# A change to a kernel

A Trainium2 kernel in raw Bass. Each change is traced through the code before it is run; then its result is given, and at the end why.

## The inputs

The reference program's inputs, by name, type and shape:

~~~text
L0_attn_u: float32 [2, 4096, 256]
L0_attn_pre_norm_w: float32 [256]
L0_attn_in_proj_w: float32 [768, 256]
L0_attn_short_w: float32 [768, 1, 3]
L0_attn_short_b: float32 [768]
L0_attn_log_poles: float32 [256, 16, 1]
L0_attn_residues: float32 [256, 16]
L0_attn_D_skip: float32 [256]
L0_attn_out_proj_w: float32 [256, 256]
L0_attn_post_norm_w: float32 [256]
L0_attn_l1_w: float32 [672, 256]
L0_attn_l2_w: float32 [672, 256]
L0_attn_l3_w: float32 [256, 672]
L0_ffn_W1: float32 [1024, 256]
L0_ffn_b1: float32 [1024]
L0_ffn_W2: float32 [256, 1024]
L0_ffn_b2: float32 [256]
L0_ffn_scale: float32 []
~~~

## The kernel

This version passes the check below. Parts that the changes do not touch are left out, as marked.

~~~python
from contextlib import ExitStack
import concourse.bass as bass
from concourse import mybir
ALU = mybir.AluOpType
ACT = mybir.ActivationFunctionType
F32 = mybir.dt.float32
F32R = mybir.dt.float32r
P = 128
B, L, D = 2, 4096, 256
TOKENS = B * L
KB = D // P
STATES = 16
TAPS = 3
ZB = 3 * D // P
# ... lines 15 to 18 left out
FULL, REST = FF // P, FF % P
FB = FULL + 1
H = 1024
HB = H // P
EPS_LN, EPS_RMS = 1e-5, 1e-6
TA = 512
CA = TA // P
UA = TOKENS // TA
# ... lines 27 to 30 left out
QUAD = 4
TOEPS_EARLY = 2
TC = 256
CC = TC // P
UC = TOKENS // TC
UCB = UC // B
LORA = 4
def valid(n, units):
    return 0 <= n < units
def wait(eng, sem, value):
    if value > 0:
        eng.wait_ge(sem, value)
# ... lines 43 to 49 left out
def build(nc, x, pre_w, in_w, short_w, short_b, lp_chan, lp_group, lp_flat, res_chan, res_group,
          d_skip, out_w, post_w, l1_w, l2_w, l3_w, w1, b1, w2, b2, scale, out):
    x2_dram = nc.dram_tensor("x2_scratch", (P, KB, TOKENS), F32, kind="Internal").ap()
    taps_dram = nc.dram_tensor("taps_scratch", (D, 2 * CH), F32, kind="Internal").ap()
    toep_dram = nc.dram_tensor("toep_scratch", (GROUPS - TOEPS_EARLY, P, GC, CH), F32, kind="Internal").ap()
    lora_dram = nc.dram_tensor("lora_scratch", (4 * LORA, D), F32, kind="Internal").ap()
    with ExitStack() as whole:
        def sb(ctx, name, shape, dt=F32):
            return ctx.enter_context(nc.sbuf_tensor(name, shape, dt))
        def ps(ctx, name, shape):
            return ctx.enter_context(nc.psum_tensor(name, shape, F32))
        def sem(ctx, name):
            return ctx.enter_context(nc.semaphore(name))
        ident = sb(whole, "ident", [P, P])
        neg_half = sb(whole, "neg_half", [P, 2, CA])
# ... lines 65 to 73 left out
        wout = [sb(whole, f"wout_{s}", [P, KB, D], F32R) for s in "hl"]
        wl1 = [sb(whole, f"wl1_{s}", [P, KB, FULL * P], F32R) for s in "hl"]
        wl2 = [sb(whole, f"wl2_{s}", [P, KB, FULL * P], F32R) for s in "hl"]
        wrest = [sb(whole, f"wrest_{s}", [P, KB, 2 * REST], F32R) for s in "hl"]
        wl3 = [sb(whole, f"wl3_{s}", [P, FULL, D], F32R) for s in "hl"]
        wstack = sb(whole, "wstack", [3 * REST, D], F32R)
        with ExitStack() as early:
# ... lines 81 to 86 left out
            own = sb(early, "own", [P, 2, KB * B, BC])
            own_high = sb(early, "own_high", [P, 2, KB * B, BC])
            later = sb(early, "later", [P, 2, KB * B, BC])
            x2_out = [sem(early, f"x2_out{i}") for i in range(2)]
# ... lines 91 to 95 left out
            phase_a(nc, whole, sb, ps, sem, locals())
            phase_b(nc, sb, ps, sem, locals())
        phase_c(nc, sb, ps, sem, locals())
def phase_a(nc, whole, sb, ps, sem, v):
    ident, neg_half, seq = v["ident"], v["neg_half"], v["seq"]
    norm_scale, norm_shift = v["norm_scale"], v["norm_shift"]
    x2_dram, taps_dram = v["x2_dram"], v["taps_dram"]
# ... lines 103 to 109 stand in the diff
        win = sb(ctx, "win", [P, KB, 3 * D])
        win_r = [win_high, sb(ctx, "win_l", [P, KB, 3 * D], F32R)]
        pre = sb(ctx, "pre", [P, KB])
        sw = sb(ctx, "sw", [P, ZB, TAPS])
        sbias = sb(ctx, "sbias", [P, ZB])
        lpc = sb(ctx, "lpc", [P, KB, STATES])
        rc = sb(ctx, "rc", [P, KB, STATES])
        dsk = sb(ctx, "dsk", [P, KB])
        back = sb(ctx, "back", [P, CH])
# ... lines 119 to 125 stand in the diff
        apart = sb(ctx, "apart", [P, CA])
        apart2 = sb(ctx, "apart2", [P, CA])
        spread_sum = sb(ctx, "spread_sum", [P, CA])
# ... lines 129 to 159 stand in the diff
            if n is None:
                return range(FIRST_POWERS)
            if not 0 <= n <= LAST_POWERS:
                return range(0)
            at = FIRST_POWERS + 2 * (2 * n + i // 3)
            return range(at, min(at + 2, KB * STATES))
        def matrices_at(u):
            steps_left, count = UA - LAST_POWERS - 3, GROUPS - TOEPS_EARLY
            i = u - LAST_POWERS - 3
            return range(TOEPS_EARLY + i * count // steps_left, TOEPS_EARLY + (i + 1) * count // steps_left)
# ... lines 170 to 176 stand in the diff
            def load_rows(u):
                if u >= XBUFS:
                    sp.wait_ge(S["zn_done"], rows_done(u - XBUFS))
                    sp.wait_ge(S["zn_first"], ROWS_HERE)
                sp.dma_start(xa[:, u % XBUFS], x_rows[u]).then_inc(x_in[u % XBUFS], 16)
            load_rows(0)
            for k in range(KB):
                sp.dma_start(win[:, k], v["in_w"][k * P:(k + 1) * P]).then_inc(win_in[k], 16)
            load_rows(1)
            for dst, src in ((sw, v["short_w"]), (sbias, v["short_b"]), (dsk, v["d_skip"])):
                sp.dma_start(dst[:], src).then_inc(small_in, 16)
            for u in range(2, XBUFS + 1):
                load_rows(u)
            for u in range(UA):
                if u + XBUFS + 1 < UA:
                    load_rows(u + XBUFS + 1)
# ... lines 193 to 201 left out
                if u > LAST_POWERS + 2:
                    for g in matrices_at(u):
                        sp.dma_start(v["toep_dram"][g - TOEPS_EARLY], toeplitz_rows(taps_dram, g)
                                     ).then_inc(v["toep_written"], 16)
                if u == LAST_POWERS + 1:
                    sp.wait_ge(S["taps_ready"], KB + 1)
                    sp.dma_start(taps_dram.rearrange("(p k) t -> p k t", k=KB), taps[:]
# ... lines 209 to 222 stand in the diff
            nc.gpsimd.affine_select(ident[:], ident[:], [[-1, P]], ALU.is_equal, 0.0, base=0,
                                    channel_multiplier=1).then_inc(S["consts"], 1)
            def scan_consts():
                own, own_high, later = v["own"], v["own_high"], v["later"]
                nc.gpsimd.iota(v["to_end"][:], [[0, 1]], base=CH - 1, channel_multiplier=-1,
                               allow_small_or_imprecise_dtypes=True).then_inc(v["bconst"], 1)
                nc.gpsimd.iota(v["ahead"][:], [[-1, CH]], base=CH, channel_multiplier=0,
# ... lines 230 to 237 left out
                for t, base in zip(rows, (0, -P // 2)):
                    nc.gpsimd.affine_select(t, t, [[-pair_rows, 2], [-STATES, KB], [0, B * BC]], ALU.is_ge, 0.0,
                                            base=base, channel_multiplier=1).then_inc(v["bconst"], 1)
                pool.wait_ge(v["bconst"], 8)
                for t, base in zip(rows, (0, P // 2)):
                    nc.gpsimd.affine_select(t, t, [[pair_rows, 2], [STATES, KB], [0, B * BC]], ALU.is_ge, 0.0,
# ... lines 244 to 246 left out
                nc.gpsimd.tensor_tensor(own[:], own[:], own_high[:], ALU.add).then_inc(v["bconst"], 1)
                pool.wait_ge(v["bconst"], 11)
                nc.gpsimd.memset(own[:, :, :, BC - 1:], 0.0).then_inc(v["bconst"], 1)
            def row_scales(u):
                cols = slice(u * CA, (u + 1) * CA)
                even, odd = stats[:, u % 2, :, 1:3], stats[:, u % 2, :, 4:6]
                done = CHAIN * u
                pool.wait_ge(S["bn_done"], CA * (u + 1))
                nc.gpsimd.tensor_tensor(apart[:], stats[:, u % 2, :, 1], stats[:, u % 2, :, 4], ALU.subtract
                                        ).then_inc(S["chain"], 1)
                nc.gpsimd.tensor_tensor(both[:], even, odd, ALU.add).then_inc(S["chain"], 1)
                pool.wait_ge(S["chain"], done + 1)
                nc.gpsimd.tensor_scalar(apart[:], apart[:], (D / 4.0) ** 0.5, None, ALU.mult
                                        ).then_inc(S["chain"], 1)
                pool.wait_ge(S["chain"], done + 2)
                nc.gpsimd.tensor_scalar(minus[:], both[:, :, 0], -0.5, None, ALU.mult).then_inc(S["chain"], 1)
                pool.wait_ge(S["chain"], done + 3)
                nc.gpsimd.tensor_tensor(apart2[:], apart[:], apart[:], ALU.mult).then_inc(S["chain"], 1)
                pool.wait_ge(S["chain"], done + 5)
                nc.gpsimd.tensor_tensor(spread_sum[:], apart2[:], both[:, :, 1], ALU.add
                                        ).then_inc(S["chain"], 1)
                pool.wait_ge(S["chain"], done + 6)
                nc.gpsimd.tensor_scalar(arg[:, 0], spread_sum[:], 1.0 / D, EPS_LN, ALU.mult, ALU.add
                                        ).then_inc(S["chain"], 1)
                nc.gpsimd.tensor_scalar(arg[:, 1], spread_sum[:], (1.0 + EPS_RMS) / D, EPS_RMS * EPS_LN,
                                        ALU.mult, ALU.add).then_inc(S["chain"], 1)
                pool.wait_ge(S["chain"], done + 8)
                nc.gpsimd.tensor_tensor(norm_scale[:, :, cols], arg[:], neg_half[:], ALU.pow
                                        ).then_inc(S["chain"], 1)
                pool.wait_ge(S["chain"], done + 9)
# ... lines 277 to 305 stand in the diff
            act.dma_start(lpc[:], v["lp_chan"]).then_inc(lpc_in, 16)
            act.dma_start(rc[:], v["res_chan"]).then_inc(rc_in, 16)
            act.dma_start(pre[:], v["pre_w"]).then_inc(pre_in, 16)
            act.wait_ge(S["consts"], 2)
            nc.scalar.activation(warm[:], neg_half[:, 0, 0:1], ACT.Exp)
            act.wait_ge(lpc_in, 16)
            def powers(steps):
                for i in steps:
                    wait(act, S["tap_sum"], i - POWERS + 1)
                    s, kb = divmod(i, KB)
                    nc.scalar.activation(pole_pow[:, i % POWERS], back[:], ACT.Exp,
                                         scale=lpc[:, kb, s:s + 1]).then_inc(S["tap_exp"], 1)
            def norm_rows(u, chunks):
                act.wait_ge(x_in[u % XBUFS], 16 * (u // XBUFS + 1))
                act.wait_ge(S["root_done"], 2 * u + 1)
                wait(act, S["zt_done"], KB * (u - 1))
                for c in chunks:
                    col = u * CA + c
                    nc.scalar.activation(zn[:, u % 2, c], xa[:, u % XBUFS, c], ACT.Identity,
                                         scale=norm_scale[:, 1, col:col + 1],
                                         bias=norm_shift[:, 1, col:col + 1]).then_inc(S["zn_done"], 1)
# ... lines 327 to 351 stand in the diff
                act.wait_ge(win_in[k], 16)
                nc.scalar.activation(win_r[0][:, k], win[:, k], ACT.Copy, scale=pre[:, k:k + 1]
                                     ).then_inc(S["win_high_done"], 1)
            powers(powers_at(None)[8:])
            norm_rows(0, range(CA - ROWS_HERE))
            for b in range(KB):
                turned_high(0, b)
            norm_rows(1, range(CA))
            act.wait_ge(small_in, 16 * 3)
            for n in range(UA + 2):
                for i in range(ZB):
                    if valid(n, UA):
                        first_tap(n, i)
                    if i in (0, 3) and valid(n + 1, UA):
                        turned_high(n + 1, i // 3)
                    if i in (1, 3) and valid(n - 1, UA):
                        gate_rows(n - 1, i // 2)
                    if i >= 2 and valid(n + 2, UA):
# ... lines 370 to 372 left out
                if n == LAST_POWERS + 3:
                    act.wait_ge(v["poles_in"], 48)
                    act.wait_ge(v["bconst"], 2)
                    nc.scalar.activation(v["collect_first"][:], v["lpb_first"][:, 0:QUAD * P], ACT.Exp,
                                         scale=v["to_end"][:, 0:1]).then_inc(v["collect_early"], 1)
        @block.vector
        def _(dve):
            nc.vector.memset(taps[:], 0.0).then_inc(S["taps_ready"], 1)
            def measure(u, c):
                if c == 0:
                    dve.wait_ge(x_in[u % XBUFS], 16 * (u // XBUFS + 1))
                    wait(dve, S["chain"], CHAIN * (u - 2) + 2)
                nc.vector.bn_stats(stats[:, u % 2, c], xa[:, u % XBUFS, c]).then_inc(S["bn_done"], 1)
            def long_taps(steps):
                dve.wait_ge(S["taps_ready"], 1)
                for i in steps:
# ... lines 389 to 391 left out
                    nc.vector.scalar_tensor_tensor(taps[:, kb, 0:CH], pole_pow[:, i % POWERS],
                                                   rc[:, kb, s:s + 1], taps[:, kb, 0:CH],
                                                   ALU.mult, ALU.add).then_inc(S["tap_sum"], 1)
            def skip_tap():
                dve.wait_ge(S["tap_sum"], KB * STATES)
                for k in range(KB):
                    nc.vector.tensor_tensor(taps[:, k, CH - 1:CH], taps[:, k, CH - 1:CH],
# ... lines 399 to 411 stand in the diff
            for c in range(CA):
                measure(0, c)
            dve.wait_ge(rc_in, 16)
            long_taps(powers_at(None)[:8])
            for c in range(CA):
                measure(1, c)
            dve.wait_ge(S["root_done"], 1)
            for c in range(CA - ROWS_HERE, CA):
                norm_here(c)
            dve.wait_ge(pre_in, 16)
            for k in range(KB):
                dve.wait_ge(S["win_high_done"], k + 1)
                nc.vector.scalar_tensor_tensor(win_r[1][:, k], win[:, k], pre[:, k:k + 1],
                                               win_r[0][:, k].bitcast(F32), ALU.mult, ALU.subtract
                                               ).then_inc(S["win_low_done"], 1)
            for b in range(KB):
                turned_low(0, b)
            long_taps(powers_at(None)[8:])
            for c in range(CA):
                measure(2, c)
            dve.wait_ge(small_in, 16 * 3)
            for n in range(UA + 2):
# ... lines 434 to 441 stand in the diff
                            turned_low(n + 1, i // 3)
                    elif valid(n + 3, UA):
# ... lines 444 to 450 stand in the diff
                    skip_tap()
        @block.tensor
        def _(pe):
            pe.wait_ge(S["consts"], 6)
            def turn_rows(u, b):
                pe.wait_ge(S["zn_done"], rows_done(u))
                pe.wait_ge(S["zn_first"], ROWS_HERE)
                if u > 0:
                    pe.wait_ge(S["zl_done"], KB * u + b)
                for c in range(CA):
                    mm = nc.tensor.transpose(turned_bank(u, b)[:, c * P:(c + 1) * P], zn[:, u % 2, c, b * P:(b + 1) * P], ident[:])
# ... lines 462 to 494 stand in the diff
            pe.wait_ge(S["chain"], CHAIN - 1)
            keep_running(spare, 15)
            pe.wait_ge(S["root_done"], 1)
            keep_running(spare, 3)
            for c in range(ROWS_HERE):
                pe.wait_ge(S["zn_first"], c + 1)
                keep_running(spare, 3)
            pe.wait_ge(S["zn_done"], 1)
            keep_running(spare, 3)
            for n in steps():
                for i in range(ZB):
                    if n == i == 0:
                        keep_running(spare, 4)
                        for b in range(KB):
                            pe.wait_ge(S["zh_done"], b + 1)
                            keep_running(spare, 4)
                    if valid(n, UA):
                        project(n, i)
                    if i == 0 and valid(n + 1, UA):
                        turn_rows(n + 1, 0)
                    if i == 2 and n == UA:
                        pe.wait_ge(S["zl_done"], KB * UA)
                        keep_running(last_spare, 11)
                    if i == 2 and valid(n - 1, UA):
                        turn_gated(n - 1, 1)
                    if i == 2 and n == UA:
                        keep_running(last_spare, 13)
                    if i == 3 and valid(n + 1, UA):
                        turn_rows(n + 1, 1)
                    if i == 4 and valid(n, UA):
                        turn_gated(n, 0)
def phase_b(nc, sb, ps, sem, v):
# ... lines 527 to 529 left out
    TOEPS, HALF = 8, P // 2
    PAIRS = GC // KB
    SEAM = GROUPS - 4
    with ExitStack() as ctx:
# ... lines 534 to 537 left out
        decay = sb(ctx, "decay", [P, 2, 2 * KB * B * BC])
# ... lines 539 to 543 left out
        ps_s = [ps(ctx, f"ps_s{i}", [P, KB * COLS]) for i in range(2)]
        ps_y = [ps(ctx, f"ps_y{i}", [P, 2, 512]) for i in range(2)]
# ... lines 546 to 561 left out
        def gather_first(eng, k, c, pairs, done):
            row = k * COLS + c
            eng.dma_start(v["yin"][pairs, k, c * CH:(c + 1) * CH],
                          seq[row:row + 1, pairs].rearrange("p i k c -> p i (k c)")).then_inc(done, 16)
        def pairs_of(g):
            return slice(g * PAIRS, (g + 1) * PAIRS)
        block = ctx.enter_context(nc.Block())
        @block.sync
        def _(sp):
# ... lines 571 to 581 left out
            for i in range(2):
                sp.wait_ge(v["x2_out"][i], 16 * UA // 2)
            sp.dma_start(v["x2s"][:], v["x2_dram"][:, :, 0:TC]).then_inc(v["x2_in"], 16)
            sp.wait_ge(y_done, SEAM)
            for c in range(CC):
                gather_first(sp, 0, c, slice(0, SEAM * PAIRS), v["y_first"][0])
            sp.wait_ge(y_done, GROUPS)
            for c in range(CC):
                gather_first(sp, 0, c, slice(SEAM * PAIRS, P), v["y_first"][1])
            sp.wait_ge(v["x2_in"], 16)
        @block.gpsimd
        def _(pool):
# ... lines 594 to 608 left out
            for k, (dst, at) in enumerate(((v["wl2"], 0), (v["wl1"], REST))):
                pool.wait_ge(raw_in[k], 16)
                for kk in range(KB):
                    nc.gpsimd.tensor_scalar(raw[:, k, kk], raw[:, k, kk], post[:, kk:kk + 1], 1.0,
                                            ALU.mult, ALU.mult).then_inc(split, 1)
# ... lines 614 to 617 left out
                for piece, (high, low) in parts:
                    nc.gpsimd.tensor_copy(high, piece).then_inc(split, 1)
# ... lines 620 to 629 left out
            for k, (stage, high, low) in enumerate(((raw_out, wout[0][:], wout[1][:]),
# ... lines 631 to 634 left out
                nc.gpsimd.tensor_copy(high, stage).then_inc(split, 1)
                count += 1
                pool.wait_ge(split, count)
                nc.gpsimd.tensor_tensor(low, stage, high.bitcast(F32), ALU.subtract).then_inc(split, 1)
# ... lines 639 to 657 left out
        def _(act):
            act.wait_ge(poles_in, 48)
            act.wait_ge(bconst, BCONSTS)
            def gather(q):
                wait(act, s_mm, QUAD * (q - 1))
                first = q * QUAD
# ... lines 664 to 670 left out
            def powers(g):
                wait(act, scan_done, g - 1)
                nc.scalar.activation(decay[:, g % 2], later[:].rearrange("p a c j -> p (a c j)"), ACT.Copy,
                                     scale=pole_chunk[:, g:g + 1]).then_inc(decay_done, 1)
# ... lines 675 to 677 left out
            def take(g):
                act.wait_ge(y_mm, g + 1)
                nc.scalar.activation(seq[:, pairs_of(g)].rearrange("p (r a) k c -> p r (a k c)", r=2),
                                     ps_y[g % 2][:, :, 0:2 * P], ACT.Copy).then_inc(y_done, 1)
            nc.scalar.activation(pole_chunk[:], lpg[:], ACT.Exp, scale=float(CH)).then_inc(pole_done, 1)
# ... lines 683 to 698 left out
        def _(dve):
# ... lines 700 to 704 left out
            for g in range(GROUPS):
# ... lines 706 to 708 left out
                nc.vector.scalar_tensor_tensor(inflow[:, g % 2, :, 1:], ends, rg[:, g:g + 1],
                                               own[:].rearrange("p a c j -> p a (c j)")[:, :, 0:KB * COLS - 1],
                                               ALU.mult, ALU.mult).then_inc(inflow_done, 1)
# ... lines 712 to 714 left out
                nc.vector.tensor_tensor_scan(state[:, g % 2].rearrange("p a c -> p (a c)"), decay[:, g % 2],
                                             inflow[:, g % 2].rearrange("p a c -> p (a c)"), 0.0,
                                             ALU.mult, ALU.add).then_inc(scan_done, 1)
        @block.tensor
        def _(pe):
            def states_of(g):
# ... lines 721 to 725 left out
                for j in range(PAIRS):
                    at = (g % QUAD) * P + j * 2 * STATES
                    weights = v["collect_first"] if g < QUAD else collect[:, g // QUAD % 2]
                    mm = nc.tensor.matmul(ps_s[g % 2][j * 2 * STATES:(j + 1) * 2 * STATES],
# ... lines 730 to 732 left out
                mm.then_inc(s_mm, 1)
# ... lines 734 to 736 left out
            for g in range(GROUPS):
# ... lines 738 to 746 left out
                for j in range(PAIRS):
                    for k in range(KB):
                        mm = nc.tensor.matmul(out_of(g, j)[k * HALF:(k + 1) * HALF],
                                              seq[:, g * PAIRS + j, k], matrix[:, KB * j + k],
                                              start=(j % 2 == 0), stop=False, skip_group_check=True)
                mm.then_inc(toep_mm, 1)
                pe.wait_ge(spread_done, g + 1)
                pe.wait_ge(scan_done, g + 1)
                for a in range(2):
                    for r in range(2):
                        rows = slice(r * HALF, (r + 1) * HALF)
                        mm = nc.tensor.matmul(out_of(g, 2 * r + a), state[rows, g % 2, a], spread[rows, g % 2],
                                              start=False, stop=(a == 1), skip_group_check=True)
                mm.then_inc(y_mm, 1)
            for _ in range(18):
                nc.tensor.transpose(ps_s[0][:], v["ident"][:], v["ident"][:])
def phase_c(nc, sb, ps, sem, v):
    ident, neg_half, seq = v["ident"], v["neg_half"], v["seq"]
# ... lines 765 to 767 left out
    x2_dram, lora_dram, yin = v["x2_dram"], v["lora_dram"], v["yin"]
# ... lines 769 to 779 left out
    with ExitStack() as ctx:
# ... lines 781 to 793 left out
        yt = [sb(ctx, f"yt_{s}", [P, KB, TC], F32R) for s in "hl"]
        yrow = sb(ctx, "yrow", [P, 2, CC, D])
        rows = sb(ctx, "rows", [P, CC, D])
        zt = [sb(ctx, f"mt_{s}", [P, KB, TC], F32R) for s in "hl"]
        xt = [sb(ctx, f"xt_{s}", [P, KB, TC], F32R) for s in "hl"]
        gate = sb(ctx, "gate", [P, 2, TC])
        prod = sb(ctx, "prod", [P, 2, TC])
        pt = [sb(ctx, f"pt_{s}", [P, FULL, TC], F32R) for s in "hl"]
# ... lines 802 to 804 left out
        ht = [sb(ctx, f"ht_{s}", [P, HB, TC], F32R) for s in "hl"]
# ... lines 806 to 815 left out
        sums = sb(ctx, "sums", [P, CC])
        mark_act = sb(ctx, "mark_act", [P, 1])
        ps_t = ps(ctx, "ps_rt", [P, KB, TC])
# ... lines 819 to 829 left out
        S = {n: sem(ctx, "c_" + n) for n in names.split()}
# ... lines 831 to 856 left out
        def _(sp):
# ... lines 858 to 876 left out
            for n in steps():
                w = n - OUT_AT
                made, first = batch_of_rows(n), batch_of_weights(n)
                if first is not None:
                    sp.wait_ge(S["weight_add"], ADDS * first + ADDS // 2)
# ... lines 882 to 888 left out
                if valid(n + 2, UC):
# ... lines 890 to 892 left out
                    sp.dma_start(x2s[:], x2_dram[:, :, (n + 2) * TC:(n + 3) * TC]).then_inc(S["x2_in"], 16)
# ... lines 894 to 907 left out
                    sp.dma_start(scale_s[:], bass.AP(v["scale"].tensor, 0, [[0, P], [1, 1]])
                                 ).then_inc(S["consts_in"], 16)
# ... lines 910 to 916 left out
        def _(pool):
            def inverse_root(var, to, done, n):
                pool.wait_ge(S[var], n + 1)
                nc.gpsimd.tensor_tensor(sc[:, to], sc[:, to], neg_half[:, 0, 0:CC], ALU.pow
                                        ).then_inc(S[done], 1)
# ... lines 922 to 946 left out
        def _(act):
            def high_parts(made, pieces):
                for i in pieces:
                    adds = KB * (i + 1) if i < LORA else LORA * (KB + i - LORA + 1)
                    act.wait_ge(S["weight_add"], ADDS * made + adds)
                    src, high, low = piece(i)
                    nc.scalar.activation(high, src, ACT.Copy).then_inc(S["weight_high"], 1)
            def load_table(function):
                nc.scalar.activation(mark_act[:], neg_half[:, 0, 0:1], function)
            def first_norm(n):
                act.wait_ge(S["xa_in"], 16 * (n + 1))
                for c in range(CC):
                    col = n * CC + c
                    nc.scalar.activation(xa[:, c], xa[:, c], ACT.Identity, scale=ln_scale[:, col:col + 1],
                                         bias=ln_shift[:, col:col + 1]).then_inc(S["xhat_done"], 1)
            def product_high(n, m):
# ... lines 963 to 965 left out
                high, src = product_views(m)[:2]
                nc.scalar.activation(high, src, ACT.Copy).then_inc(S["ph_done"], 1)
# ... lines 968 to 973 left out
            def last_norm(w, c):
                act.wait_ge(S["f_shift"], 3 * (w + 1))
                act.wait_ge(S["f_stat"], 2 * CC * (w + 1))
                nc.scalar.activation(frow[:, c], frow[:, c], ACT.Identity, scale=sc[:, 2, c:c + 1],
                                     bias=shift[:, 2, c:c + 1]).then_inc(S["f_norm"], 1)
            def hidden(h):
# ... lines 980 to 982 left out
                for m in range(HB):
# ... lines 984 to 990 left out
                    nc.scalar.activation(hid[:, m % HIDS], block_of, ACT.Gelu,
                                         bias=b1s[:, m:m + 1]).then_inc(S["hid_done"], 1)
                    if m == 1:
                        act.wait_ge(S["hid_done"], b)
                        nc.scalar.activation(ht[0][:, 0], hid[:, 0], ACT.Copy).then_inc(S["hh_even"], 1)
            for n in steps():
                u, h, w = n - 1, n - FFN_AT, n - OUT_AT
                made, first = batch_of_rows(n), batch_of_weights(n)
# ... lines 999 to 1017 left out
                if valid(u, UC):
                    act.wait_ge(S["xt_mm"], u + 1)
                    wait(act, S["h_mm"], HB * u)
                    nc.scalar.activation(xt[0][:], ps_t[:], ACT.Copy).then_inc(S["xh_done"], 1)
                if valid(n + 1, UC):
# ... lines 1023 to 1027 left out
                    for c in range(CC):
                        nc.scalar.activation(rows[:, c], yrow[:, (n + 1) % 2, c], ACT.Square,
                                             accum_out=sums[:, c:c + 1]).then_inc(S["squared"], 1)
                    act.wait_ge(S["rms_done"], n + 2)
                    for c in range(CC):
                        nc.scalar.activation(rows[:, c], yrow[:, (n + 1) % 2, c], ACT.Copy,
                                             scale=sc[:, 3, c:c + 1]).then_inc(S["zm_done"], 1)
# ... lines 1035 to 1037 left out
                    nc.scalar.activation(zt[0][:], ps_t[:], ACT.Copy).then_inc(S["zh_done"], 1)
# ... lines 1039 to 1044 left out
        def _(dve):
# ... lines 1046 to 1055 left out
            def split_low(low, src, high, done):
                nc.vector.tensor_tensor(low, src, high.bitcast(F32), ALU.subtract).then_inc(S[done], 1)
            def gate_y(n, part):
                if part == 0:
# ... lines 1060 to 1068 left out
                    nc.vector.tensor_tensor(ordered, back, ordered, ALU.mult).then_inc(S["yf_done"], 1)
# ... lines 1070 to 1090 left out
            def product_low(n, m):
                high, src, low = product_views(m)
                if m < ACT_HIGHS:
                    dve.wait_ge(S["ph_done"], ACT_HIGHS * n + m + 1)
                else:
                    dve.wait_ge(S["prod_done"], FB * n + m + 1)
                    nc.vector.tensor_copy(high, src).then_inc(S["high_here"], 1)
# ... lines 1098 to 1121 left out
            def scaled_odd(made):
                dve.wait_ge(S["xl_done"], UCB * made + 1)
                dve.wait_ge(S["consts_in"], 16 * 3)
                cols = [t[:, :, 2:2 + 4 * LORA:2].bitcast(F32) for t in xt]
                nc.vector.tensor_tensor(odd[:], cols[0], cols[1], ALU.add).then_inc(S["odd_done"], 1)
# ... lines 1127 to 1146 left out
            def low_part(made, i, done):
                dve.wait_ge(S["weight_high"], PIECES * made + i + 1)
                src, high, low = piece(i)
                split_low(low, src, high, done)
            def last_sum(w):
# ... lines 1152 to 1155 left out
                nc.vector.tensor_tensor(frow[:], ps_w[:], b2s[:].unsqueeze(1).broadcast_to([P, CC, D]),
                                        ALU.add).then_inc(S["f_done"], 1)
# ... lines 1158 to 1166 left out
            for n in steps():
                u, h, w = n - 1, n - FFN_AT, n - OUT_AT
                made, first = batch_of_rows(n), batch_of_weights(n)
# ... lines 1170 to 1229 left out
                if valid(n, UC):
# ... lines 1231 to 1233 left out
                    nc.vector.tensor_tensor(acc, ps_m[:], acc, ALU.add).then_inc(S["a_done"], 1)
# ... lines 1235 to 1240 left out
                    for c in range(CC):
                        nc.vector.scalar_tensor_tensor(x1[:, n % KEPT, c], acc[:, c], sc[:, 0, c:c + 1],
                                                       xb[:, c], ALU.mult, ALU.add).then_inc(S["x1_done"], 1)
                if valid(n + 1, UC):
                    dve.wait_ge(S["zh_done"], n + 2)
# ... lines 1246 to 1259 left out
        def _(pe):
            def product(out, lhs, rhs, blocks, closed=True, passes=PASSES, low_ready=None,
                        filler=0):
                todo = [(a, b, kk) for a, b in passes for kk in range(blocks)]
                for j, (a, b, kk) in enumerate(todo):
# ... lines 1265 to 1267 left out
                    mm = nc.tensor.matmul(out, lhs(a, kk), rhs(b, kk), start=(j == 0),
# ... lines 1269 to 1275 left out
            def transpose_unit(dst, src):
                for b in range(KB):
                    for c in range(CC):
                        mm = nc.tensor.transpose(dst[:, b, chunk(c)], src[:, c, b * P:(b + 1) * P], ident[:])
                return mm
            def mlp_block(n, m):
# ... lines 1282 to 1285 left out
                if m == 0:
                    keep_running(BEFORE_HIGH.get(n, 0))
                    pe.wait_ge(S["zh_done"], n + 1)
                bank = ring[m % RING]
                if m < FULL:
                    for side, w in enumerate((wl1, wl2)):
                        mm = product(bank[:, side], lambda a, kk: w[a][:, kk, m * P:(m + 1) * P],
# ... lines 1293 to 1295 left out
                else:
                    mm = product(bank[0:2 * REST, 0], lambda a, kk: wrest[a][:, kk],
                                 lambda b, kk: zt[b][:, kk], KB)
                mm.then_inc(S["ml_mm"], 1)
            def out_projection(n):
# ... lines 1301 to 1310 left out
                for c in range(CC):
                    mm = product(ps_o[:, c], lambda a, kk: yt[a][:, kk, chunk(c)],
                                 lambda b, kk: wout[b][:, kk], KB)
                mm.then_inc(S["o_mm"], 1)
            def mlp_down(n):
# ... lines 1316 to 1322 left out
                for c in range(CC):
                    product(ps_m[:, c], lambda a, m: pt[a][:, m, chunk(c)],
                            lambda b, m: wl3[b][:, m], FULL, closed=False)
                    mm = nc.tensor.matmul(ps_m[:, c], pstack[:, chunk(c)], wstack[:],
                                          start=False, stop=True)
                mm.then_inc(S["m_mm"], 1)
            def ffn_up(h, n, first):
                pe.wait_ge(S["xl_done"], h + 1)
                for m in range(HB):
# ... lines 1332 to 1337 left out
                    if first is not None:
                        pe.wait_ge(S["weight_low1"], LORA * first + m * P // D + 1)
                    product(ring[(m + 2) % RING][:, 0], lambda a, kk: we1[a][:, kk, m * P:(m + 1) * P],
                            lambda b, kk: xt[b][:, kk], KB).then_inc(S["h_mm"], 1)
            def ffn_down(h, c):
# ... lines 1343 to 1348 left out
                mm = product(ps_w[:, c], lambda a, m: ht[a][:, m, chunk(c)], lambda b, m: we2[b][:, m], HB,
                             low_ready=(S["hl_done"], HB * (h + 1)) if c == 0 else None)
                if c == CC - 1:
                    mm.then_inc(S["w2_mm"], 1)
            def turn_scaled(n):
# ... lines 1354 to 1365 left out
                wait(pe, S["zl_done"], n)
                transpose_unit(ps_t, rows).then_inc(S["zt_mm"], 1)
            def turn_second(u):
                pe.wait_ge(S["xn_done"], CC * (u + 1))
                pe.wait_ge(S["zl_done"], min(u + 2, UC))
                wait(pe, S["xl_done"], u)
                transpose_unit(ps_t, rows).then_inc(S["xt_mm"], 1)
            for n in steps():
                u, h = n - 1, n - FFN_AT
                first = batch_of_weights(n)
# ... lines 1376 to 1443 left out
~~~

## The check

Each version is built for the chip and then run in the instruction-level simulator with its race detector on. The run must end, and the outputs must be finite and agree with the reference within bounds. A version can fail by a data race, a semaphore race, a deadlock, NaN or inf, wrong values, a read of memory that it has not written, or a refusal by the build. The simulator fills memory that was never written with NaN and refuses most reads of bytes that still belong to an earlier tile.

## Change 1, to the kernel above

~~~diff
--- before.py
+++ after.py
@@ -103,7 +103,7 @@
     POWERS = 16
     FIRST_POWERS, LAST_POWERS = 18, 3
     ROWS_HERE = 2
-    HALF, HALO, SLOTS, XBUFS = TA // 2, TAPS - 1, 3, 3
+    HALF, OVER, SLOTS, XBUFS = TA // 2, TAPS - 1, 5, 3
     ORDER = (2, 4, 3, 5, 0, 1)
     with ExitStack() as ctx:
         win_high = sb(ctx, "win_h", [P, KB, 3 * D], F32R)
@@ -119,7 +119,7 @@
         warm = sb(ctx, "warm", [P, 1])
         pole_pow = sb(ctx, "pole_pow", [P, POWERS, CH])
         taps = sb(ctx, "taps", [P, KB, 2 * CH])
-        zero_halo = sb(ctx, "zero_halo", [P, KB, HALO])
+        zero = sb(ctx, "zero", [P, OVER])
         xa = sb(ctx, "xa", [P, XBUFS, CA, D])
         stats = sb(ctx, "stats", [P, 2, CA, 6])
         both = sb(ctx, "both", [P, CA, 2])
@@ -129,31 +129,33 @@
         minus = sb(ctx, "minus", [P, CA])
         arg = sb(ctx, "arg", [P, 2, CA])
         zn = sb(ctx, "zn", [P, 2, CA, D])
-        zt = [sb(ctx, f"zt_{s}", [P, 2, KB, HALO + TA], F32R) for s in "hl"]
-        conv = sb(ctx, "conv", [P, ZB - KB, TA])
-        x2c = sb(ctx, "x2c", [P, 2, KB, TA])
+        zt = [sb(ctx, f"zt_{s}", [P, 2, KB, TA], F32R) for s in "hl"]
+        conv = sb(ctx, "conv", [P, ZB - KB, OVER + TA])
+        x2c = sb(ctx, "x2c", [P, 2, KB, OVER + TA])
         x2_tap = sb(ctx, "x2_tap", [P, TA])
         xv = sb(ctx, "xv", [P, KB, TA])
         ps_t = ps(ctx, "ps_t", [P, TA])
-        ps_x = ps(ctx, "ps_x", [P, CA, P])
-        ps_z = [ps(ctx, f"ps_z{i}", [P, 2, TA]) for i in range(SLOTS)]
+        ps_x = [ps(ctx, f"ps_x{j}", [P, CA, P]) for j in range(KB)]
+        ps_z = [ps(ctx, f"ps_z{i}", [P, TA]) for i in range(SLOTS)]
         win_in = [sem(ctx, f"win_in{k}") for k in range(KB)]
         lpc_in, rc_in, pre_in, small_in = (sem(ctx, n) for n in ("lpc_in", "rc_in", "pre_in", "small_in"))
         x_in = [sem(ctx, f"x_in{i}") for i in range(XBUFS)]
         x2_out = v["x2_out"]
         names = """taps_out consts tap_exp tap_sum taps_ready win_high_done win_low_done bn_done chain root_done
-                   halo_done zn_done zn_first zt_done zh_done zl_done z_mm tap_done tap_extra mid_done conv_done x2_done
+                   carried x2_carried opened zn_done zn_first zt_done zh_done zl_done z_mm tap_done tap_extra mid_done conv_done x2_done
                    xv_done xt_done xs_done"""
         S = {n: sem(ctx, "a_" + n) for n in names.split()}
         CHAIN = 9
         x_rows = v["x"].rearrange("(n c p) d -> n p c d", c=CA, p=P)
-        def conv_of(m, u):
-            out = x2c[:, u % 2, m] if m < KB else conv[:, m - KB]
-            return out.rearrange("p (a t) -> p a t", a=2)
+        def sums(m, u):
+            return x2c[:, u % 2, m] if m < KB else conv[:, m - KB]
+        def sums_of(m, u, tap):
+            at = TAPS - 1 - tap
+            return sums(m, u)[:, at:at + TA]
         def slot(b):
             return ps_z[b % SLOTS]
-        def tap_of(b, tap):
-            return slot(b)[:, :, tap:tap + HALF]
+        def opens(u):
+            return u % (UA // B) == 0
         def steps():
             return range(-2, UA + 2)
         def powers_at(n, i=0):
@@ -170,7 +172,7 @@
         def rows_done(u):
             return CA * (u + 1) - ROWS_HERE
         def turned_bank(u, b):
-            return ps_x[:].rearrange("p c t -> p (c t)") if (u, b) == (0, 1) else ps_t[:]
+            return ps_x[0][:].rearrange("p c t -> p (c t)") if (u, b) == (0, 1) else ps_t[:]
         block = ctx.enter_context(nc.Block())
         @block.sync
         def _(sp):
@@ -209,14 +211,14 @@
                                  ).then_inc(S["taps_out"], 16)
                 sp.wait_ge(S["x2_done"], u + 1)
                 sp.wait_ge(S["conv_done"], ZB * (u + 1))
-                sp.dma_start(x2_dram[:, :, u * TA:(u + 1) * TA], x2c[:, u % 2]).then_inc(x2_out[u % 2], 16)
+                sp.dma_start(x2_dram[:, :, u * TA:(u + 1) * TA], x2c[:, u % 2, :, 0:TA]).then_inc(x2_out[u % 2], 16)
             sp.wait_ge(S["taps_out"], 16)
         @block.gpsimd
         def _(pool):
             nc.gpsimd.iota(back[:], [[-1, CH]], base=CH - 1, channel_multiplier=0,
                            allow_small_or_imprecise_dtypes=True).then_inc(S["consts"], 1)
             nc.gpsimd.memset(neg_half[:], -0.5).then_inc(S["consts"], 1)
-            nc.gpsimd.memset(zero_halo[:], 0.0).then_inc(S["consts"], 1)
+            nc.gpsimd.memset(zero[:], 0.0).then_inc(S["consts"], 1)
             nc.gpsimd.memset(v["neg_one"][:], -1.0).then_inc(S["consts"], 1)
             nc.gpsimd.memset(ident[:], 1.0).then_inc(S["consts"], 1)
             pool.wait_ge(S["consts"], 5)
@@ -277,29 +279,32 @@
                 for kind in (1, 0):
                     nc.gpsimd.tensor_tensor(norm_shift[:, kind, cols], norm_scale[:, kind, cols], minus[:],
                                             ALU.mult).then_inc(S["root_done"], 1)
-            def halo(u):
-                wait(pool, S["zh_done"], KB * u)
-                wait(pool, S["zl_done"], KB * u)
-                wait(pool, S["z_mm"], ZB * (u - 1))
-                first = u % (UA // B) == 0
-                for part in zt:
-                    before = zero_halo[:] if first else part[:, 1 - u % 2, :, TA:].bitcast(F32)
-                    nc.gpsimd.tensor_copy(part[:, u % 2, :, 0:HALO], before).then_inc(S["halo_done"], 1)
+            def carry(u, j):
+                pool.wait_ge(S["xv_done"], KB * u + j + 1)
+                pair = conv[:].rearrange("p (a k) t -> p k a t", k=KB)[:, j]
+                nc.gpsimd.tensor_copy(pair[:, :, 0:OVER], pair[:, :, TA:]).then_inc(S["carried"], 1)
+            def carry_x2(u):
+                pool.wait_ge(S["x2_done"], u + 1)
+                pool.wait_ge(S["conv_done"], ZB * (u + 1))
+                wait(pool, x2_out[1 - u % 2], 16 * ((u + 1) // 2))
+                nc.gpsimd.tensor_copy(x2c[:, 1 - u % 2, :, 0:OVER], x2c[:, u % 2, :, TA:]
+                                      ).then_inc(S["x2_carried"], 1)
             scan_consts()
             for n in steps():
-                if valid(n + 1, UA):
-                    halo(n + 1)
                 if valid(n + 2, UA):
                     row_scales(n + 2)
                 if valid(n, UA):
                     for j in range(KB):
                         pool.wait_ge(S["conv_done"], ZB * n + 2 * (j + 1))
                         wait(pool, S["xt_done"], KB * (n - 1) + j + 1)
-                        nc.gpsimd.tensor_tensor(xv[:, j], conv[:, j], conv[:, KB + j], ALU.mult
+                        nc.gpsimd.tensor_tensor(xv[:, j], conv[:, j, 0:TA], conv[:, KB + j, 0:TA], ALU.mult
                                                 ).then_inc(S["xv_done"], 1)
+                        carry(n, j)
+                        if j == 0 and n > 0:
+                            carry_x2(n - 1)
                     pool.wait_ge(S["conv_done"], ZB * n + 5)
                     pool.wait_ge(S["tap_extra"], n + 1)
-                    nc.gpsimd.tensor_tensor(x2c[:, n % 2, 0], x2c[:, n % 2, 0], x2_tap[:], ALU.add
+                    nc.gpsimd.tensor_tensor(sums_of(0, n, 2), sums_of(0, n, 2), x2_tap[:], ALU.add
                                             ).then_inc(S["x2_done"], 1)
         @block.scalar
         def _(act):
@@ -327,25 +332,27 @@
             def turned_high(u, b):
                 act.wait_ge(S["zt_done"], KB * u + b + 1)
                 wait(act, S["z_mm"], ZB * (u - 1))
-                wait(act, S["halo_done"], KB * u)
-                nc.scalar.activation(zt[0][:, u % 2, b, HALO:], turned_bank(u, b), ACT.Copy).then_inc(S["zh_done"], 1)
+                nc.scalar.activation(zt[0][:, u % 2, b], turned_bank(u, b), ACT.Copy).then_inc(S["zh_done"], 1)
             def first_tap(u, i):
                 m, b = ORDER[i], ZB * u + i
                 act.wait_ge(S["z_mm"], b + 1)
                 if i < 2 * KB:
-                    wait(act, S["xv_done"], KB * (u - 1) + i // 2 + 1)
+                    wait(act, S["carried"], KB * (u - 1) + i // 2 + 1)
                 else:
-                    wait(act, x2_out[u % 2], 16 * (u // 2))
-                nc.scalar.activation(conv_of(m, u), tap_of(b, 2), ACT.Identity, scale=sw[:, m, 2:3],
+                    wait(act, S["x2_carried"], u)
+                if opens(u):
+                    nc.scalar.activation(sums(m, u)[:, 0:OVER], zero[:], ACT.Identity, scale=1.0,
+                                         bias=sbias[:, m:m + 1]).then_inc(S["opened"], 1)
+                nc.scalar.activation(sums_of(m, u, 0), slot(b)[:], ACT.Identity, scale=sw[:, m, 0:1],
                                      bias=sbias[:, m:m + 1]).then_inc(S["tap_done"], 1)
                 if i == 4:
                     wait(act, S["x2_done"], u)
-                    nc.scalar.activation(x2_tap[:].rearrange("p (a t) -> p a t", a=2), tap_of(b, 0), ACT.Copy,
-                                         scale=sw[:, m, 0:1]).then_inc(S["tap_extra"], 1)
+                    nc.scalar.activation(x2_tap[:], slot(b)[:], ACT.Copy, scale=sw[:, m, 2:3]
+                                         ).then_inc(S["tap_extra"], 1)
             def gate_rows(u, j):
                 act.wait_ge(S["xt_done"], KB * u + j + 1)
                 nc.scalar.activation(seq[:, :, j, u * CA:(u + 1) * CA],
-                                     ps_x[:].rearrange("p c h -> p h c"), ACT.Copy).then_inc(S["xs_done"], 1)
+                                     ps_x[j][:].rearrange("p c h -> p h c"), ACT.Copy).then_inc(S["xs_done"], 1)
             powers(powers_at(None)[:8])
             act.wait_ge(pre_in, 16)
             for k in range(KB):
@@ -399,13 +406,13 @@
                                             dsk[:, k:k + 1], ALU.add).then_inc(S["taps_ready"], 1)
             def turned_low(u, b):
                 dve.wait_ge(S["zh_done"], KB * u + b + 1)
-                high = zt[0][:, u % 2, b, HALO:]
-                nc.vector.tensor_tensor(zt[1][:, u % 2, b, HALO:], turned_bank(u, b), high.bitcast(F32), ALU.subtract
+                high = zt[0][:, u % 2, b]
+                nc.vector.tensor_tensor(zt[1][:, u % 2, b], turned_bank(u, b), high.bitcast(F32), ALU.subtract
                                         ).then_inc(S["zl_done"], 1)
             def add_tap(u, i, tap, done):
                 m, b = ORDER[i], ZB * u + i
-                nc.vector.scalar_tensor_tensor(conv_of(m, u), tap_of(b, tap), sw[:, m, tap:tap + 1],
-                                               conv_of(m, u), ALU.mult, ALU.add).then_inc(S[done], 1)
+                nc.vector.scalar_tensor_tensor(sums_of(m, u, tap), slot(b)[:], sw[:, m, tap:tap + 1],
+                                               sums_of(m, u, tap), ALU.mult, ALU.add).then_inc(S[done], 1)
             def norm_here(c):
                 nc.vector.tensor_scalar(zn[:, 0, c], xa[:, 0, c], norm_scale[:, 1, c:c + 1],
                                         norm_shift[:, 1, c:c + 1], ALU.mult, ALU.add).then_inc(S["zn_first"], 1)
@@ -434,8 +441,8 @@
                 for i in range(ZB):
                     if valid(n, UA):
                         dve.wait_ge(S["tap_done"], ZB * n + i + 1)
-                        if i == 4:
-                            dve.wait_ge(S["tap_extra"], n + 1)
+                        if opens(n):
+                            dve.wait_ge(S["opened"], ZB * (n * B // UA) + i + 1)
                         add_tap(n, i, 1, "conv_done" if i == 4 else "mid_done")
                     if i in (0, 3):
                         if valid(n + 1, UA):
@@ -444,7 +451,7 @@
                         measure(n + 3, i - 1 if i < 3 else i - 2)
                     if valid(n, UA) and i != 4:
                         dve.wait_ge(S["mid_done"], (ZB - 1) * n + (i if i < 4 else 4) + 1)
-                        add_tap(n, i, 0, "conv_done")
+                        add_tap(n, i, 2, "conv_done")
                     if i in (0, 3):
                         long_taps(powers_at(n, i))
                 if n == LAST_POWERS:
@@ -462,33 +469,34 @@
                 mm.then_inc(S["zt_done"], 1)
             def turn_gated(u, j):
                 pe.wait_ge(S["xv_done"], KB * u + j + 1)
-                wait(pe, S["xs_done"], KB * u + j)
+                wait(pe, S["xs_done"], KB * (u - 1) + j + 1)
                 if u == 0:
                     pe.wait_ge(S["zl_done"], KB)
                 for c in range(CA):
-                    mm = nc.tensor.transpose(ps_x[:, c], xv[:, j, c * P:(c + 1) * P], ident[:])
+                    mm = nc.tensor.transpose(ps_x[j][:, c], xv[:, j, c * P:(c + 1) * P], ident[:])
                 mm.then_inc(S["xt_done"], 1)
             def project(u, i):
                 m, b = ORDER[i], ZB * u + i
                 wait(pe, S["conv_done"], b - SLOTS + 1)
+                if (b - SLOTS) % ZB == 4:
+                    wait(pe, S["tap_extra"], (b - SLOTS) // ZB + 1)
                 if i == 0:
                     if u == 0:
                         pe.wait_ge(S["win_low_done"], KB)
                     pe.wait_ge(S["zh_done"], KB * (u + 1))
-                    pe.wait_ge(S["halo_done"], KB * (u + 1))
                     pe.wait_ge(S["zl_done"], KB * (u + 1))
                 for a in range(2):
-                    cols = slice(a * HALF, (a + 1) * HALF + HALO)
+                    cols = slice(a * HALF, (a + 1) * HALF)
                     passes = [(w, r, k) for w, r in ((0, 0), (1, 0), (0, 1)) for k in range(KB)]
                     for j, (w, r, k) in enumerate(passes):
-                        mm = nc.tensor.matmul(slot(b)[:, a, 0:HALF + HALO], win_r[w][:, k, m * P:(m + 1) * P],
+                        mm = nc.tensor.matmul(slot(b)[:, cols], win_r[w][:, k, m * P:(m + 1) * P],
                                               zt[r][:, u % 2, k, cols], start=(j == 0),
                                               stop=(j == len(passes) - 1))
                 mm.then_inc(S["z_mm"], 1)
             def keep_running(dst, count):
                 for _ in range(count):
                     nc.tensor.transpose(dst, ident[:], ident[:])
-            spare, last_spare = ps_z[SLOTS - 1][:, 0, 0:P], ps_t[:, 0:P]
+            spare, last_spare = ps_z[SLOTS - 1][:, 0:P], ps_t[:, 0:P]
             keep_running(spare, 16)
             pe.wait_ge(S["bn_done"], CA)
             keep_running(spare, 20)
~~~

### Trace

1. The hunks in diff order.
   - Constants: HALO becomes OVER (2), SLOTS goes 3 to 5.
   - `zero_halo` [P,2,2] becomes `zero` [P,2].
   - zt loses its halo. conv and x2c gain two columns (514). ps_x becomes two tensors and ps_z becomes five tensors [P,512]. The semaphore halo_done goes; carried, x2_carried and opened come. Helpers `sums`, `sums_of` and `opens` are new.
   - turned_bank names ps_x[0].
   - The x2 DMA reads columns 0:TA.
   - The memset now fills `zero`.
   - Pool: `halo` gives way to `carry` and `carry_x2`; xv and the x2 add use new slices.
   - ACT: turned_high loses a wait; first_tap starts with tap 0 and may open; x2_tap takes tap 2; gate_rows reads ps_x[j].
   - DVE: new slices; the tap_extra wait at i == 4 goes; an opened wait comes; the last tap is 2.
   - PE: turn_gated's count, project's tap_extra wait, 256-column halves, and spare.

2. Space. PSUM: ps_t 1 bank, ps_x 2, ps_z 5 makes 8, and eight exist. SBUF: each zt goes 8224 to 8192 bytes, while conv and x2c each go 8192 to 8224. These cancel and `zero` is smaller, so there is no growth.

3. Arithmetic. Before, out[t] = w2·z[t] + w1·z[t-1] + w0·z[t-2] + bias. Now `at = TAPS - 1 - tap`: tap 0 writes columns 2:514 with bias, tap 1 adds to 1:513, and tap 2 adds to 0:512. Column 512 ends with w0·z[510] + w1·z[511] + bias, and column 513 with w0·z[511] + bias. Copied to columns 0 and 1, they lack exactly the next unit's taps. The bias enters once. The result is the same sum in another order.

4. Opening units. UA = 16, so `opens` holds for u = 0 and 8. ACT writes columns 0:2 as 1.0·0 + bias. DVE waits for `ZB * (n * B // UA) + i + 1`: i+1 at n = 0 and 6+i+1 at n = 8, matching one opened increment per i. Who writes `zero` before ACT reads it? ACT itself waits only for consts 2, but norm_rows waits for root_done, which Pool increments after `pool.wait_ge(S["consts"], 5)`. That closes it.

5. Is the pair view right? "p (a k) t -> p k a t" at j gives conv blocks j and 2+j. ORDER gives i = 0,1 blocks 0,2 and i = 2,3 blocks 1,3, so `i // 2` is the right j.
   - Carry waits for xv_done 2u+j+1 before overwriting the columns xv read.
   - ACT at u = 1, i = 0 waits for carried 1; at u = 1, i = 2 for 2; at u = 15, i = 3 for 30. At u = 0 the values are -1 and 0, so no wait.
   - The source columns 512:514 are also rewritten only after carried. DVE receives the order through tap_done.

6. x2. carry_x2(u) waits for x2_done u+1 and conv_done 6(u+1), so all taps of both blocks are in. Its destination last served unit u-1. For u = 1 that is x2_out[0] ≥ 16; for u = 2, x2_out[1] ≥ 16; for u = 14, x2_out[1] ≥ 112, seven units (1 to 13). All are exact. ACT's former x2_out wait now comes through x2_carried ≥ u, whose carry_x2(u-1) waited for `16 * (u // 2)` on x2_out[u % 2]. At unit 8 the carried values land first and opening then overwrites them. The DMA reads 0:512 after x2_done, and the next write there follows its completion count.

7. Can the new waits form a cycle? Take n = 1.
   - Pool does xv(1,0) after conv_done 8, which needs ACT taps i = 0,1 and carried 1, both reachable. Then carry(1,0), then carry_x2(0), which needs x2_done 1 and conv_done 6, already past. xv(1,1) needs xt_done 2 from turn_gated(0,1), which PE issues at n = 1, i = 2.
   - ACT i = 4 needs x2_carried 1, issued before xv(1,1).
   - row_scales(n+2) waits for bn_done of measures finished in DVE step n-1.
   - At n = 15 there is no row_scales, and carry_x2(14) is the last. No cycle.

8. turn_gated and ps_x. turn_gated(u,j) needs the previous reader of ps_x[j], gate_rows(u-1,j), whose count is 2(u-1)+j+1, exactly the wait. For u = 5, j = 0 it is 9, given at ACT n = 5, i = 1, while PE asks at n = 5, i = 4. For u = 0, `zl_done ≥ KB` protects the early use of ps_x[0].

9. Slots. b reuses the bank of b-5, and the wait is conv_done ≥ b-4. When (b-5) % 6 == 4, ACT's second reader matters: b = 9 waits for tap_extra 1 and b = 93 for 15. At b = 3 the value is 0, no wait. PE therefore cannot overwrite an i = 4 bank still being read. `spare` is in slot 4, written by the same queue before b = 4, and nothing else reads it earlier.

10. Accumulation. Both halves of a slot share a bank and run one after the other. The second half's start clears bits over the bank but leaves the first half's data, as the Trainium skill's PSUM page states. The first group has already stopped, and columns 256:512 then overwrite and accumulate properly.

11. The removed DVE wait for tap_extra. At i = 4 ACT issues tap_done and then `activation(x2_tap[:], slot(b)[:], ...)`. DVE waits for tap_done and opened only, then reads the same slot for tap 1. Do these meet? For n = 1, i = 4 nothing orders them, so two engines may read one bank together. No bytes conflict: x2_tap and x2c are distinct outputs, and the slot is only read. But the Trainium skill's PSUM page says colliding reads by ScalarE and VectorE on one bank and quadrant raise PSUM_COLLISION and return wrong data. On silicon this is a real hazard. Whether the simulator's detector counts two reads as a conflict is not settled by the printed lines; an ordinary byte race needs a write.

12. The Pool add. It waits for conv_done 6n+5 (DVE tap 1 of i = 4) and tap_extra n+1, then adds to 0:512. DVE's next writes touch block 1. ACT overwrites x2_tap only after x2_done ≥ u. Closed.

13. zt. turned_high waits for z_mm 6(u-1), the last matmul of unit u-2. project reads 0:256 and 256:512, both written under zh_done and zl_done. No reader of a halo remains in the printed lines.

14. Legality. Pool touches only SBUF, DVE takes one PSUM operand, and fp32 slices at columns 1 and 2 are element-aligned.

15. Weighing. Sums, counts, carries and slot reuse close. The riskiest new access is carry_x2's write to the other x2c buffer, closed by its x2_out wait. The one open point is the read beside a read of step 11, possible on a schedule but without a write. The forecast leans to a pass, with a bank-conflict report as the main alternative.

Verdict before the run: it passes the check (chance of passing: 62 in 100).

### Result

The version failed with a data race.

~~~text
PsumBankConflict: PSUM bank conflict (core 0): DVE READ(ps_z4) and the earlier Activation READ(ps_z4) both use PSUM bank 7, partitions 0-31, and nothing orders them: the earlier instruction is Activation instruction #51 and engine DVE is only synchronized with Activation instructions through #50.
Prior Instruction I-863 : ACT Activation out=[dt.float32@x2_tap_set:[[512, 128], [1, 512]]] in=[dt.float32@ps_z4_set:[[512, 128], [1, 512]], 0, dt.float32@sw_set+2:[[18, 128], [1, 1]], 0] func=ActivationFunctionType.Copy  update:S[a_tap_extra]++1
Current Instruction I-1691 : DVE TensorScalarPtr wait:S[a_opened]>=5 out=[dt.float32@x2c_set+1:[[2056, 128], [1, 512]]] in=[dt.float32@ps_z4_set:[[512, 128], [1, 512]], dt.float32@sw_set+1:[[18, 128], [1, 1]], dt.float32@x2c_set+1:[[2056, 128], [1, 512]]] op0=AluOpType.mult reverse0=False op1=AluOpType.add reverse1=False apply_transpose=False is_tensor_scalar_addr=False is_scalar_tensor_tensor=True is_tensor_tensor_scan=False negate_second_output=False  update:S[a_conv_done]++1
~~~

## Trying a fix

Step 11 found this fault. In the message, DVE I-1691 reads `ps_z4` after only `a_opened` >= 5, while ACT I-863, instruction #51, reads it for `x2_tap`; DVE is synchronized through #50. The deleted `tap_extra` wait at `i == 4` must return.

~~~diff
--- before.py
+++ after.py
@@ -442,4 +442,6 @@
                     if valid(n, UA):
                         dve.wait_ge(S["tap_done"], ZB * n + i + 1)
+                        if i == 4:
+                            dve.wait_ge(S["tap_extra"], n + 1)
                         if opens(n):
                             dve.wait_ge(S["opened"], ZB * (n * B // UA) + i + 1)
~~~

At i == 4 DVE now starts tap 1 only after ACT has finished its second read of the slot, in every unit. ACT reaches that read after `x2_done` >= n, which comes from the previous unit, so the wait adds no cycle. Other slots have one ACT reader, already covered by `tap_done`. PE reuse keeps its waits, and space is unchanged. The remaining risk is a hidden fault in the carries or in left-out lines. Chance of passing: 90 in 100.

The patched version passed the check.

The patched version passed, which confirms the missing `tap_extra` order and that no further fault stops the check; it was not run on a chip. The patch cures the fault and gives up only the overlap of DVE's tap 1 with ACT's copy at `i == 4`, which was the fault itself. By the code, PE's own `tap_extra` wait in `project` is now redundant, since that block's `conv_done` follows `tap_extra`. Where the try says that other slots have one ACT reader, it holds for the blocks with `i != 4`, not for slots: the `i == 4` blocks 4, 10, 16, 22 and 28 fall in slots 4, 0, 1, 2 and 3, so each of the five slots gets a second ACT read in turn.

## Why change 1 failed

The deciding rule is that ScalarE and VectorE may not use one PSUM bank and quadrant together, reads included. It comes from the message and agrees with the Trainium skill's PSUM page. Before the change, `dve.wait_ge(S["tap_extra"], n + 1)` at `i == 4` kept DVE's first add behind ACT's second read. A chip would likely be harmed too: for colliding reads that page reports status 1004 and mostly wrong data.

The trace in hindsight. Step 11 found the exact pair, then treated it as unsettled: "an ordinary byte race needs a write". That put a byte rule where the bank rule decides, although the page cited in the same step includes reads against reads. The check counts such a pair as a data race.

Step 11 took n = 1 as its example, while the reported wait value belongs to n = 0; the missing order is the same in every unit. Step 15 then ranked `carry_x2`'s write as the riskiest new access and leaned to a pass, although that write is ordered by its `x2_out` wait and no printed wait puts DVE's read behind ACT's copy in any unit.

Step 9 remains correct: PE's wait protects slot reuse, but it orders PE with ACT, not DVE with ACT. The patched version passed with the counts of the other steps unchanged.

To carry over. When a change removes a wait between ACT and DVE around a PSUM tile, list every ACT read of that bank, including one issued after the semaphore DVE still waits on. Two reads of one bank and quadrant by different engines need an order even when no bytes are written.
